# A change to a kernel

A Trainium2 kernel in raw Bass. Each change is traced through the code before it is run; then its result is given, and at the end why.

## The inputs

The reference program's inputs, by name, type and shape:

~~~text
x: float32 [2, 128, 64, 64]
L0_conv_qkv_w: float32 [2, 384, 128]
L0_conv_qkv_b: float32 [2, 384]
L0_conv_rpb: float32 [2, 4, 13, 13]
L0_conv_proj_w: float32 [2, 128, 128]
L0_conv_proj_b: float32 [2, 128]
L0_conv_ln_g: float32 [128]
L0_conv_ln_b: float32 [128]
L1_conv_norm_w: float32 [128]
L1_conv_norm_b: float32 [128]
L1_conv_in_proj_w: float32 [512, 128]
L1_conv_conv_w: float32 [256, 4]
L1_conv_conv_b: float32 [256]
L1_conv_x_proj_w: float32 [40, 256]
L1_conv_dt_proj_w: float32 [256, 8]
L1_conv_dt_proj_b: float32 [256]
L1_conv_A_log: float32 [256, 16]
L1_conv_D: float32 [256]
L1_conv_out_proj_w: float32 [128, 256]
L2_attn_Wq: float32 [128, 128]
L2_attn_Wk: float32 [128, 128]
L2_attn_Wv: float32 [128, 128]
L2_ffn_router_w: float32 [128, 8]
L2_ffn_router_b: float32 [8]
L2_ffn_expert_w: float32 [8, 128, 128]
L2_ffn_expert_b: float32 [8, 128]
L3_attn_w_attn: float32 [128, 384]
L3_attn_w_proj: float32 [128, 128]
L3_ffn_sigma: float32 [16]
L3_ffn_phi: float32 [4096, 16]
L3_ffn_M_u: float32 [4, 3, 128, 128]
L3_ffn_M_phi_plus: float32 [4, 16, 128, 128]
L3_ffn_M_phi_minus: float32 [4, 16, 128, 128]
L3_ffn_log_weights: float32 [4]
L3_ffn_gumbel: float32 [4]
~~~

## The kernel

This version passes the check below. Parts that the changes do not touch are left out, as marked.

~~~python
from contextlib import ExitStack
import numpy as np
import concourse.bass as bass
from concourse import mybir
F32 = mybir.dt.float32
BF16 = mybir.dt.bfloat16
U32 = mybir.dt.uint32
F32R = mybir.dt.float32r
ALU = mybir.AluOpType
ACT = mybir.ActivationFunctionType
AX = mybir.AxisListType.X
P = 128
BATCH = 2
HW = 64
T = HW * HW
TOK = BATCH * T
CH = 512
# ... lines 18 to 21 left out
TR, TC = 8, 16
# ... lines 23 to 26 left out
NK = 16
# ... lines 28 to 49 left out
BR, BC = WR + OFF_R, WC + OFF_C
RPB = 2 * KW - 1
PAD_R, PAD_C = TR - 1 + OFF_R - (KW - 1), TC - 1 + OFF_C - (KW - 1)
PR, PC = PAD_R + BR - OFF_R + KW - 1, PAD_C + BC - OFF_C + KW - 1
# ... lines 54 to 70 left out
class Memory:
# ... lines 72 to 81 left out
    def sb(self, name, shape, dt=F32):
        return self.ctx.enter_context(self.nc.sbuf_tensor(name, shape, dt))
    def ps(self, name, shape, dt=F32):
        return self.ctx.enter_context(self.nc.psum_tensor(name, shape, dt))
    def sem(self, name):
        self.sems.append(self.ctx.enter_context(self.nc.semaphore(name)))
        return self.sems[-1]
# ... lines 89 to 105 left out
        mm = Memory(nc, c)
        loaded, turned, made = mm.sem("const_loaded"), mm.sem("const_turned"), mm.sem("const_made")
# ... lines 108 to 128 left out
def layer_norm(nc, k, tag, src, dst, eps, gain=None, shift=None, add_to=None):
# ... lines 130 to 189 left out
def group_norm(nc, k, tag, src, dst):
    with ExitStack() as c:
# ... lines 192 to 195 left out
        part = m.sb(f"{tag}_part", [P, BATCH])
# ... lines 197 to 199 left out
        stat, meaned, step, varied, rooted, done = (m.sem(f"{tag}_s{n}") for n in range(6))
# ... lines 201 to 234 left out
SB = 4
# ... lines 236 to 238 left out
def causal_attention(nc, k, tag, heads, dv, scale, buffers, score_max, score_exp, feed, loads, out_of, keep=None):
    B = len(buffers)
    banks = 1 if keep else (SB * (dv + 1) + CH - 1) // CH
    with ExitStack() as c:
# ... lines 243 to 253 left out
        loaded = [m.sem(f"{tag}_loaded{u}") for u in range(B)]
# ... lines 255 to 265 left out
        stored = [m.sem(f"{tag}_stored{u}") for u in range(B)]
# ... lines 267 to 437 left out
def add_attention(nc, k, tag, image, X, ctx_out, w_out):
    with ExitStack() as c:
# ... lines 440 to 442 left out
        turned, copied, mixed, added = (m.sem(f"{tag}_{n}") for n in ("turned", "copied", "mixed", "added"))
# ... lines 444 to 468 left out
        def _(dve):
            for g in range(NSB):
                dve.wait_ge(mixed if w_out is not None else turned, g + 1)
                src = mix_ps if w_out is not None else turn_ps
# ... lines 473 to 479 left out
E_RING, M_RING, PW_RING, O_RING = 3, 2, 4, 4
# ... lines 481 to 507 left out
def split_qkv(nc, k, tag, XN, w, v_all, qk_dram):
    with ExitStack() as c:
# ... lines 510 to 512 left out
        part = [[m.sb(f"{tag}_part{u}{n}", [P, T], F32R) for n in range(2)] for u in range(2)]
        ready, high, low, v_ready, v_copied = (m.sem(f"{tag}_{n}") for n in ("ready", "high", "low", "v_ready", "v_copied"))
        stored = [m.sem(f"{tag}_stored{u}") for u in range(2)]
# ... lines 516 to 542 left out
        def _(dve):
# ... lines 544 to 548 left out
            for g in range(BATCH * NB):
                b = g // NB
                dve.wait_ge(v_ready, g + 1)
                src = v_ps[:, g % 2, :].rearrange("p (t h d) -> p h t d", t=4, h=NH3)
# ... lines 553 to 564 left out
def attention_pairs(nc, k, tag, scale, v_all, qk_dram, ctx_dram, den_dram):
    with ExitStack() as c:
# ... lines 567 to 575 left out
        rows = m.sb(f"{tag}_rows", [4 * SB, 2, P], F32R)
        loaded, placed = ([m.sem(f"{tag}_{n}{u}") for u in range(2)] for n in ("loaded", "placed"))
        stored = [m.sem(f"{tag}_stored{n}") for n in range(O_RING)]
# ... lines 579 to 591 left out
        def half(B):
# ... lines 593 to 636 left out
        def _(pe):
            def score(e):
                p, (s, j, q0) = e // STEPS3, work[e % STEPS3]
                B = p * NSB + s
# ... lines 641 to 677 left out
            def weigh(e):
                p, (s, j, q0) = e // STEPS3, work[e % STEPS3]
                B = p * NSB + s
# ... lines 681 to 698 left out
        def _(act):
            def copy_rows(B):
# ... lines 701 to 703 left out
                act.activation(rows[:, B % 2, :], exp_ps[0:4 * SB, turn_slot(B) % E_RING, 0:P], ACT.Copy).then_inc(drained, 1)
            def copy_out(B):
                act.wait_ge(used, BLOCK_END[B])
                if B >= O_RING:
                    act.wait_ge(stored[B % O_RING], 64 * (B // O_RING))
                r = half(B)
                act.activation(out[r:r + HB, B % O_RING, :], out_ps[r:r + HB, :], ACT.Copy).then_inc(emitted, 1)
# ... lines 711 to 726 left out
        def _(dve):
# ... lines 728 to 733 left out
            for n in range(TOTAL3):
# ... lines 735 to 738 left out
                if t == SB - 1 and ck == s:
                    B = p * NSB + s
# ... lines 741 to 747 left out
def add_heads(nc, tag, X, ctx_dram, den_dram, inv_dram, w_out):
    with ExitStack() as c:
# ... lines 750 to 753 left out
        den_loaded, inverted, inv_stored, divided, mixed, added = (
            m.sem(f"{tag}_{n}") for n in ("den_loaded", "inverted", "inv_stored", "divided", "mixed", "added"))
        loaded, inv_loaded = ([m.sem(f"{tag}_{n}{b}") for b in range(BATCH)] for n in ("loaded", "inv_loaded"))
# ... lines 757 to 771 left out
        def _(pe):
            for g in range(NCH):
# ... lines 774 to 776 left out
                pe.matmul(mix_ps[:, g % 2, :], w_out[:, :], ctx_out[:, g // NSB, g % NSB * CH:(g % NSB + 1) * CH], start=True, stop=True)\
                  .then_inc(mixed, 1)
        @block.gpsimd
        def _(pool):
            for b in range(BATCH):
                pool.wait_ge(loaded[b], 16)
                pool.wait_ge(inv_loaded[b], 16)
                for g in range(NSB):
                    at = slice(g * CH, (g + 1) * CH)
                    pool.tensor_tensor(ctx_out[:, b, at], ctx_out[:, b, at], inv[:, b, at], ALU.mult).then_inc(divided, 1)
        @block.vector
        def _(dve):
            dve.wait_ge(den_loaded, 16)
            dve.reciprocal(small[:, :, :], den[:, :, :]).then_inc(inverted, 1)
            for g in range(NCH):
                dve.wait_ge(mixed, g + 1)
                x = X[:, g * CH:(g + 1) * CH]
                dve.tensor_tensor(x, x, mix_ps[:, g % 2, :], ALU.add).then_inc(added, 1)
# ... lines 795 to 832 left out
def project_qkv(nc, k, tag, b, XN, w, q, kk, v):
    with ExitStack() as c:
        m = Memory(nc, c)
        ps = m.ps(f"{tag}_ps", [P, 4, CH])
        ready, high, low, copied_v = (m.sem(f"{tag}_{n}") for n in ("ready", "high", "low", "copied_v"))
# ... lines 838 to 840 left out
        def _(pe):
            for g in range(NB):
                if g:
                    pe.wait_ge(low, 2 * g)
                    pe.wait_ge(copied_v, g)
                at = slice(b * T + g * CH, b * T + (g + 1) * CH)
                for n in range(2):
                    pe.matmul(ps[:, n, :], w[:, n, :], XN[:, at], start=True, stop=True).then_inc(ready, 1)
# ... lines 849 to 851 left out
                mm.then_inc(ready, 1)
        @block.scalar
        def _(act):
            for g in range(NB):
                for n, dst in enumerate((q, kk)):
                    act.wait_ge(ready, 3 * g + n + 1)
                    act.activation(dst[0][:, g * CH:(g + 1) * CH], ps[:, n, :], ACT.Copy).then_inc(high, 1)
        @block.vector
        def _(dve):
            for g in range(NB):
                at = slice(g * CH, (g + 1) * CH)
                for n, dst in enumerate((q, kk)):
                    dve.wait_ge(high, 2 * g + n + 1)
                    dve.tensor_tensor(dst[1][:, at], ps[:, n, :], dst[0][:, at].bitcast(F32), ALU.subtract).then_inc(low, 1)
                dve.wait_ge(ready, 3 * g + 3)
# ... lines 867 to 869 left out
def experts_l2(nc, k, dram, X):
    with ExitStack() as c:
# ... lines 872 to 894 left out
        G = 8
# ... lines 896 to 905 left out
        taken, routed, expert_ready, step, e2_ready, gated, turned, gate_copied, biased, seeded, acc, mixed, flat, added = (
# ... lines 907 to 917 left out
        def _(pe):
            pe.sem_inc(expert_ready, G)
            with pe.Fori(0, TOK // (G * P)) as i:
                def experts(u):
                    pe.wait_ge(mixed, i * G + u + 1)
# ... lines 923 to 940 left out
                for u in range(G):
                    if u % 2 == 0:
                        pe.wait_ge(added, i * (G // 2) + u // 2 + 1)
                    pe.wait_ge(mixed, i * G + u + 3)
# ... lines 945 to 949 left out
        def _(act):
            act.sem_inc(flat, 2)
            with act.Fori(0, TOK // (G * P)) as i:
# ... lines 953 to 955 left out
                act.activation(gate_t[:, :], route_ps[0:G * NE, P:2 * P], ACT.Copy).then_inc(gate_copied, 1)
                for u in range(G):
                    act.wait_ge(biased, i * G + u + 1)
                    act.wait_ge(flat, i * G + u + 1)
                    act.activation(mix[:, u % 2, :], bias_ps[:, u % 2, 0:P], ACT.Copy).then_inc(seeded, 1)
        @block.vector
        def _(dve):
            dve.sem_inc(added, 1)
            dve.sem_inc(mixed, 2)
            with dve.Fori(0, TOK // (G * P)) as i:
# ... lines 966 to 1001 left out
                def add(n):
                    dve.wait_ge(flat, i * G + 2 * n + 4)
                    x = X[:, ds(i * G * P + n * 2 * P, 2 * P)]
                    dve.tensor_tensor(x, x, flat_ps[:, 0:2 * P], ALU.add).then_inc(added, 1)
                for u in range(G):
                    dve.wait_ge(expert_ready, i * G + u + 1 + G)
                    for e in range(NE):
# ... lines 1009 to 1012 left out
                        if e == 1:
                            dve.wait_ge(mixed, i * G + u + 2)
# ... lines 1015 to 1021 left out
                    dve.tensor_tensor(mix[:, u % 2, :], mix[:, u % 2, :], odd[:, :], ALU.add).then_inc(mixed, 1)
# ... lines 1023 to 1025 left out
HALF = T // 2
SUB = 64
NSUB = HALF // SUB
NF = NSUB
NQ = NF // 2
LAGS = 2 * SUB
KG = 4
NG = 2 * NK // KG
SPAN = (SUB + 1) * KG
FREQ = [f for p in range(1, NQ) for f in (p, NF - p)] + [NQ, 0]
def transforms():
    L, angle = np.arange(NSUB), np.pi / NF
    lag, src = np.zeros((NSUB, 2, NF, 3)), np.zeros((NSUB, 2, NF))
    for late in range(2):
        at = L + late
        for u, f in enumerate(FREQ):
            if u == NF - 1:
                lag[:, late, u, 0], lag[:, late, u, 2] = (-1.0) ** at, 1.0
            else:
                s, c = np.sin(angle * f * at), np.cos(angle * f * at)
                lag[:, late, u] = np.stack([s, c, -s], 1)
    lag[NSUB - 1, 1] = 0.0
    for u, f in enumerate(FREQ):
        last = u == NF - 1
        src[:, 0, u] = (-1.0) ** L if last else -np.sin(angle * f * L)
        src[:, 1, u] = 1.0 if last else np.cos(angle * f * L)
    back = np.zeros((NQ, NSUB, 2))
    for q in range(NQ - 1):
        back[q, :, 0], back[q, :, 1] = np.cos(angle * FREQ[2 * q] * L) / NF, -np.sin(angle * FREQ[2 * q] * L) / NF
    back[NQ - 1] = 0.5 / NF
    return {"c_lag_dft": lag.reshape(NSUB, 2, 3 * NF).astype(np.float32),
# ... lines 1057 to 1063 stand in the diff
    with ExitStack() as c:
        m = Memory(nc, c)
# ... lines 1066 to 1094 stand in the diff
            return ps[:, n, :].rearrange("p (g k o) -> p g o k", g=2, k=KG)[:, :, ::-1, :], at, slice(late * SUB, (late + 1) * SUB)
        @block.sync
# ... lines 1097 to 1126 stand in the diff
        where, wheref = m.sb("fw_where", [P, 8], U32), m.sb("fw_wheref", [P, 8])
        iota = m.sb("fw_iota", [P, 8])
        lw, gu, sig = m.sb("fw_lw", [P, 4]), m.sb("fw_gu", [P, 4]), m.sb("fw_sig", [P, NK])
        s1, s2 = m.sb("fw_s1", [P, NK]), m.sb("fw_s2", [P, NK])
        mats = m.sb("fw_mats", [P, 2, 4, NK, P])
        both = m.sb("fw_both", [P, 2, NK, P])
        mus = m.sb("fw_mus", [P, 4, 3, P])
        mats_loaded = [m.sem(f"fw_mats_loaded{n}") for n in range(2)]
        loaded, step, exped, rooted, rounded, split = (
            m.sem(f"fw_{n}") for n in ("loaded", "step", "exped", "rooted", "rounded", "split"))
        block = c.enter_context(nc.Block())
        EXPED, BOTH = 4, (25, 27)
        @block.sync
        def _(sp):
            sp.dma_start(lw[:, :], dram["L3_ffn_log_weights"].to_broadcast([P, 4])).then_inc(loaded, 16)
            sp.dma_start(gu[:, :], dram["L3_ffn_gumbel"].to_broadcast([P, 4])).then_inc(loaded, 16)
            sp.dma_start(sig[:, :], dram["L3_ffn_sigma"].to_broadcast([P, NK])).then_inc(loaded, 16)
            sp.dma_start(iota[:, :], dram["c_iota"]).then_inc(loaded, 16)
            sp.dma_start(back[:, :, :, :].rearrange("p q i c -> p (q i c)"), dram["c_back"].to_broadcast([P, NQ * NSUB * 2])).then_inc(loaded, 16)
            for n, name in enumerate(("L3_ffn_M_phi_plus", "L3_ffn_M_phi_minus")):
# ... lines 1147 to 1153 stand in the diff
            act.activation(s1[:, :], sig[:, :], ACT.Sqrt).then_inc(rooted, 1)
            act.wait_ge(rooted, 1)
            act.activation(s2[:, :], s1[:, :], ACT.Sqrt).then_inc(rooted, 1)
            act.wait_ge(step, EXPED)
            act.activation(small[:, 2, :], small[:, 1, :], ACT.Exp).then_inc(exped, 1)
            for a in range(2):
                act.wait_ge(step, BOTH[a])
                act.activation(nk[0][:, a, :, :], both[:, a, :, :], ACT.Copy).then_inc(rounded, 1)
        @block.vector
        def _(dve):
# ... lines 1164 to 1172 left out
            then(dve.tensor_tensor(logits[:, 0:4], lw[:, :], gu[:, :], ALU.add))
            then(dve.max(top, logits))
            then(dve.tensor_scalar(less, logits, top[:, 0:1], None, ALU.subtract))
            dve.wait_ge(exped, 1)
            then(dve.tensor_reduce(total, ex, AX, ALU.add))
            then(dve.reciprocal(inv, total))
            then(dve.tensor_scalar(soft, ex, inv, None, ALU.mult))
# ... lines 1180 to 1184 left out
            then(dve.tensor_tensor(wt, wt, soft, ALU.add))
            for r in range(4):
                last = dve.tensor_reduce(reach[:, r:r + 1], hot[:, 0:4 - r], AX, ALU.add)
            then(last)
            for r, (i0, i1) in enumerate(REACHED):
                last = dve.tensor_scalar(back[:, :, i0:i1, :], back[:, :, i0:i1, :], reach[:, r:r + 1], None, ALU.mult)
            then(last)
            for bank in range(2):
                dve.wait_ge(mats_loaded[bank], 64 if bank == 0 else 80)
                then(dve.tensor_scalar(mats[:, bank, 0, :, :], mats[:, bank, 0, :, :], wt[:, 0:1], None, ALU.mult))
                for i in range(1, 4):
                    then(dve.scalar_tensor_tensor(mats[:, bank, 0, :, :], mats[:, bank, i, :, :], wt[:, i:i + 1], mats[:, bank, 0, :, :],
                                                  ALU.mult, ALU.add))
            dve.wait_ge(rooted, 2)
            root = s2[:, :].unsqueeze(2).to_broadcast([P, NK, P])
            for a, op in enumerate((ALU.add, ALU.subtract)):
                then(dve.tensor_tensor(both[:, a, :, :], mats[:, 0, 0, :, :], mats[:, 1, 0, :, :], op))
                then(dve.tensor_tensor(both[:, a, :, :], both[:, a, :, :], root, ALU.mult))
                assert count[0] == BOTH[a]
            then(dve.tensor_scalar(mu[:, :, :], mus[:, 0, :, :], wt[:, 0:1], None, ALU.mult))
            for i in range(1, 4):
                then(dve.scalar_tensor_tensor(mu[:, :, :], mus[:, i, :, :], wt[:, i:i + 1], mu[:, :, :], ALU.mult, ALU.add))
            for a in range(2):
                dve.wait_ge(rounded, a + 1)
                dve.tensor_tensor(nk[1][:, a, :, :], both[:, a, :, :], nk[0][:, a, :, :].bitcast(F32), ALU.subtract).then_inc(split, 1)
REACHED = [(0, 4), (4, 8), (8, 16), (16, 32)]
# ... lines 1211 to 1217 stand in the diff
        ready, added, transposed, copied, table_loaded, transformed, taken = (
            m.sem(f"sf_{n}") for n in ("ready", "added", "transposed", "copied", "table_loaded", "transformed", "taken"))
        turned_stored = [m.sem(f"sf_turned_stored{n}") for n in range(UT)]
        sub_loaded = [m.sem(f"sf_sub_loaded{b}") for b in range(BATCH)]
        hat_stored = [m.sem(f"sf_hat_stored{n}") for n in range(UF)]
        block = c.enter_context(nc.Block())
        PIECES = QB * 8
        def where(n):
            return n % QB, n // QB
        @block.sync
        def _(sp):
            sp.dma_start(table[:, :], dram["c_src_dft"]).then_inc(table_loaded, 16)
            for g in range(NCH):
                b, j0 = g // (NCH // 2), g % (NCH // 2) * 4
                sp.wait_ge(copied, g + 1)
                sp.dma_start(u_time.ap()[b, j0:j0 + 4].rearrange("j r d -> r j d"), turned[:, g % UT, :, :]).then_inc(turned_stored[g % UT], 16)
                if g % (NCH // 2) == NCH // 2 - 1:
                    for n in range(UT):
                        sp.wait_ge(turned_stored[n], 16 * (g // UT + 1))
                    for h in range(2):
                        q = 2 * b + h
                        rows = u_time.ap()[b, :, h * SUB:(h + 1) * SUB, :].rearrange("j r d -> j (r d)")
                        sp.dma_start(u_sub[q * NSUB:(q + 1) * NSUB, :], rows).then_inc(sub_loaded[b], 16)
            for n in range(PIECES):
                q, ch = where(n)
                b, r0 = q // 2, q % 2 * (SUB // 2) + ch * 4
                sp.wait_ge(taken, n + 1)
                for h in range(2):
                    dst = u_freq.ap()[:, :, b, r0 + 2 * h:r0 + 2 * h + 2, :].rearrange("c f r d -> (c f) (r d)")
                    sp.dma_start(dst, u_hat[h * SUB:(h + 1) * SUB, n % UF, :]).then_inc(hat_stored[n % UF], 16)
            for n in range(UF):
                sp.wait_ge(hat_stored[n], 32 * (PIECES // UF))
        @block.tensor
        def _(pe):
            for g in range(NCH):
                if g >= 2:
                    pe.wait_ge(copied, g - 1)
# ... lines 1255 to 1257 left out
            for g in range(NCH):
# ... lines 1259 to 1265 left out
                mm.then_inc(ready, 1)
# ... lines 1267 to 1269 left out
            for n in range(PIECES):
                q, ch = where(n)
                rows = slice(q * NSUB, (q + 1) * NSUB)
                if n >= QB:
                    pe.wait_ge(taken, n - QB + 1)
                for h in range(2):
                    mm = pe.matmul(f_ps[h * SUB:(h + 1) * SUB, n % QB, :], table[rows, :], u_sub[rows, (2 * ch + h) * CH:(2 * ch + h + 1) * CH],
# ... lines 1277 to 1279 left out
        def _(act):
            for g in range(NCH):
                act.wait_ge(transposed, g + 1)
                if g >= UT:
                    act.wait_ge(turned_stored[g % UT], 16 * (g // UT))
                act.activation(turned[:, g % UT, :, :], t_ps[:, g % 2, :, :], ACT.Copy).then_inc(copied, 1)
            for n in range(PIECES):
                act.wait_ge(transformed, n + 1)
                if n >= UF:
                    act.wait_ge(hat_stored[n % UF], 32 * (n // UF))
                act.activation(u_hat[:, n % UF, :], f_ps[:, n % QB, :], ACT.Copy).then_inc(taken, 1)
        @block.vector
        def _(dve):
            for g in range(NCH):
                c8 = g % (NCH // 2)
                regime = 0 if c8 == 0 else 1 if c8 == 1 else 2 if c8 < 4 else 3
# ... lines 1296 to 1349 stand in the diff
                        late = KG if a == 1 and par == 1 else 0
# ... lines 1351 to 1357 stand in the diff
                f, g = G // NG, G % NG
                a, k0 = g // (NG // 2), g % (NG // 2) * KG
                if g == 0 and f >= 2:
                    if f % 2 == 0:
                        pe.wait_ge(y_taken, f // 2)
                    else:
                        pe.wait_ge(y_paired, 2 * (f // 2))
                pe.wait_ge(high, 4 * G + 4)
                out = y_ps[:, f % 2, :, :, :].rearrange("p b c t -> p (b c t)")
                for nn, wn in ((0, 0), (1, 0), (0, 1)):
                    if wn == 1:
                        pe.wait_ge(low, 4 * G + 4)
                    for j in range(KG):
                        mm = pe.matmul(out, nk[nn][:, a, k0 + j, :], w[wn][:, G % WB, j, :, :, :].rearrange("p b x a -> p (b x a)"),
                                       start=(g == 0 and j == 0 and nn + wn == 0), stop=(g == NG - 1 and j == KG - 1 and wn == 1))
                mm.then_inc(mixed, 1)
            lag_product(0)
            for G in range(GROUPS):
                if G + 1 < GROUPS:
                    lag_product(G + 1)
                mix(G)
        def pieces(G):
            a = G % NG // (NG // 2)
            for b in range(BATCH):
                for par in range(2):
                    yield 4 * G + 2 * b + par, b, 1 - (par ^ a)
        def w_of(n):
            return w_ps[:, n % WP, :].rearrange("p (x k) -> p k x", k=KG)
        @block.scalar
        def _(act):
            def take(f, dst):
                act.wait_ge(mixed, NG * (f + 1))
# ... lines 1390 to 1395 stand in the diff
                for n, b, par in pieces(G):
                    act.wait_ge(w_ready, n + 1)
# ... lines 1398 to 1403 stand in the diff
            X4 = X[:, :].rearrange("p (b i t) -> p b i t", b=BATCH, i=NSUB)
            def pair(q):
                dve.wait_ge(y_taken, q + 1)
                dve.wait_ge(mixed, NG * (2 * q + 2))
                if q:
                    dve.wait_ge(accumulated, 2 * NSUB * q)
                last = y_ps[:, 1, :, :, :]
                dve.tensor_tensor(y_sum[:, :, :, :], y_sb[:, :, :, :], last, ALU.add).then_inc(y_paired, 1)
                dve.tensor_tensor(y_diff[:, :, :, :], y_sb[:, :, :, :], last, ALU.subtract).then_inc(y_paired, 1)
            def accumulate(q, part, i):
                x = X4[:, :, i, ::-1]
                src = (y_sum, y_diff)[(i + part) % 2]
                n = 2 * NSUB * q + part * NSUB + i
                dve.wait_ge(y_paired, 2 * q + 2)
                if n >= NSUB:
                    dve.wait_ge(accumulated, n - NSUB + 1)
                dve.scalar_tensor_tensor(x, src[:, :, part, :], back[:, q, i, part:part + 1], x, ALU.mult, ALU.add).then_inc(accumulated, 1)
            todo = []
            for G in range(GROUPS):
                for n, b, par in pieces(G):
                    dve.wait_ge(high, n + 1)
                    dve.tensor_tensor(w[1][:, G % WB, :, b, :, par], w_of(n), w[0][:, G % WB, :, b, :, par].bitcast(F32), ALU.subtract)\
                       .then_inc(low, 1)
                    if n % 4 == 1 and G >= 17 and (G - 17) % (2 * NG) == 0:
                        q = (G - 17) // (2 * NG)
                        pair(q)
                    if G >= 18 or G == 17 and n % 4 >= 1:
                        at = n - (4 * 17 + 1)
                        accumulate(at // (2 * NSUB), at % (2 * NSUB) // NSUB, at % NSUB)
            done = 4 * GROUPS - (4 * 17 + 1)
            for at in range(done, 2 * NSUB * (NQ - 1)):
# ... lines 1435 to 1451 stand in the diff
RING, PROB_RING = 2, 4
def neighbourhood_l0(nc, k, dram, X):
    with ExitStack() as c:
        m = Memory(nc, c)
        ya, yb = m.sb("na_ya", [P, TOK]), m.sb("na_yb", [P, TOK])
        masks = m.sb("na_masks", [P, NMASK, KEYS], BF16)
        w = m.sb("na_w", [P, 2, 4 * P])
        bias = m.sb("na_bias", [P, 2, 4])
        ln = m.sb("na_ln", [P, 2])
# ... lines 1461 to 1476 left out
        group_norm(nc, k, "na_gn", X, ya)
        for layer in range(2):
            src, dst = (ya, yb) if layer == 0 else (yb, ya)
            neighbourhood(nc, k, f"na{layer}", layer, dram, src, dst, masks, w[:, layer, :], bias[:, layer, :])
        layer_norm(nc, k, "na_lnf", ya, ya, "eps5", gain=ln[:, 0:1], shift=ln[:, 1:2], add_to=X)
def neighbourhood(nc, k, tag, layer, dram, src, dst, masks, w, bias):
    with ExitStack() as c:
        m = Memory(nc, c)
        table = m.sb(f"{tag}_table", [P, NH0, BR, BC])
# ... lines 1486 to 1489 left out
        low = m.sb(f"{tag}_low", [P, RING])
# ... lines 1491 to 1503 left out
        G = NTILE * NH0
# ... lines 1505 to 1513 left out
        def _(sp):
            for a in range(TR):
                for h in range(NH0):
                    rows = bass.AP(tensor=dram["L0_rpb"].tensor, offset=((layer * NH0 + h) * PR + TR - 1 - a) * PC,
                                   ap=[[1, TC], [PC, BR], [1, BC]])
                    sp.dma_start(table[a * TC:(a + 1) * TC, h, :, :], rows).then_inc(table_loaded, 16)
            sp.wait_ge(table_loaded, 16 * TR * NH0)
        @block.gpsimd
        def _(pool):
            def image(b, at):
                for t in range(NTILE):
# ... lines 1525 to 1528 left out
                    pool.tensor_copy(q_in[:, t % RING, :].rearrange("p (r c) -> p r c", r=TR)[:, :, ::-1],
                                     view(src, b, gr * TR, TR, gc * TC, TC)).then_inc(taken, 1)
            images(pool, image)
        @block.tensor
        def _(pe):
            pe.sem_inc(qv_ready, RING)
            def image(b, at):
# ... lines 1536 to 1546 left out
                def score(g):
# ... lines 1548 to 1552 left out
                    rows = slice(h * D0, (h + 1) * D0)
# ... lines 1554 to 1591 left out
        def _(act):
# ... lines 1593 to 1596 left out
            def image(b, at):
# ... lines 1598 to 1601 left out
                for g in range(G + 6):
# ... lines 1603 to 1610 left out
                    if 2 <= g < G + 2:
                        act.wait_ge(turned, at(G, g - 1 + PROB_RING))
                        act.wait_ge(o_ready, at(G, g - 1))
                        act.activation(prob_t[:, g % RING, :], t_ps[0:KC, g % RING, 0:NKC * P], ACT.Copy).then_inc(t_copied, 1)
# ... lines 1615 to 1628 left out
        def _(dve):
# ... lines 1630 to 1634 left out
            def image(b, at):
# ... lines 1636 to 1643 left out
                for g in range(G + 1):
                    if g < G:
# ... lines 1646 to 1650 left out
                        dve.tensor_tensor_reduce(neg[:, g % RING, :].rearrange("p (r c) -> p r c", r=WR),
                                                 s_ps[:, g % RING, 0:KEYS].rearrange("p (r c) -> p r c", r=WR),
                                                 table[:, h, r0:r0 + WR, c0:c0 + WC], -1.0, -NEG * 1e8, ALU.add, ALU.min,
                                                 low[:, g % RING:g % RING + 1]).then_inc(s_read, 1)
                    if g:
# ... lines 1656 to 1660 left out
                        dve.tensor_scalar(prob[:, v % PROB_RING, :], prob[:, v % PROB_RING, :],
                                          recip[:, v % PROB_RING:v % PROB_RING + 1], None, ALU.mult).then_inc(normed, 1)
# ... lines 1663 to 1671 left out
def mamba_l1(nc, k, dram, X):
    with ExitStack() as c:
# ... lines 1674 to 1682 left out
        with ExitStack() as c2:
# ... lines 1684 to 1689 left out
            def _(sp):
                for dst, name in ((w_in, "L1_w_in"), (w_dt, "L1_w_dt"), (norm, "L1_norm")):
                    sp.dma_start(dst[:, :], dram[name]).then_inc(loaded, 16)
                for dst, name in ((w_x, "L1_w_x"), (w_out, "L1_w_out"), (cols, "L1_cols"), (a_log, "L1_a_log")):
                    sp.dma_start(dst[:, :, :], dram[name]).then_inc(loaded, 16)
# ... lines 1695 to 1703 left out
            def _(dve):
# ... lines 1705 to 1711 left out
                dve.tensor_scalar(a[:, :, :], a[:, :, :], -1.0, None, ALU.mult).then_inc(step, 1)
# ... lines 1713 to 1715 left out
def selective_scan(nc, k, X, XN, w_in, w_x, w_dt, w_out, cols, a, one, pick, dbl):
    with ExitStack() as c:
# ... lines 1718 to 1766 left out
        def _(pe):
            def into(rnd, first, ready):
                for n in range(2):
                    mm = pe.matmul(g_ps[:, n, :], w_in[:, (first + n) * P:(first + n + 1) * P], XN[:, rnd.tokens()],
                                   start=True, stop=True)
                    mm.then_inc(S[ready], 1)
# ... lines 1773 to 1824 left out
        def _(act):
            act.sem_inc(S["b_copied"], 1)
            act.sem_inc(S["added"], 1)
            def copy_x(rnd):
                act.wait_ge(S["haloed"], rnd.round(1, 1))
                for n in range(NHF):
                    act.wait_ge(S["xin_ready"], rnd.round(2, n + 1))
                    act.activation(xin[:, n, TAP:TAP + CH], g_ps[:, n, :], ACT.Copy).then_inc(S["xin_copied"], 1)
# ... lines 1833 to 1839 left out
            def copy_rows(rnd):
                act.wait_ge(S["rows_ready"], rnd.round(1, 1))
                act.activation(dbl[0:NROW, rnd.buf, :], g_ps[0:NROW, 0, :], ACT.Copy).then_inc(S["rows_copied"], 1)
# ... lines 1843 to 1860 left out
            def body(ch, rnd, tail_before):
                for s in range(UNITS):
                    n, half = s // 2, s % 2
# ... lines 1864 to 1877 left out
        def _(pool):
# ... lines 1879 to 1894 left out
            def body(ch, rnd):
                for s in range(UNITS):
                    n, half = s // 2, s % 2
# ... lines 1898 to 1906 left out
        def _(dve):
# ... lines 1908 to 1912 left out
            def taps(t):
                def step(rnd):
                    for n in range(NHF):
                        src = xin[:, n, t:t + CH]
# ... lines 1917 to 1988 left out
def build(nc, dram, out, stages=tuple(STAGES)):
    nc.disable_value_cache = True
    with ExitStack() as ctx:
        m = Memory(nc, ctx)
        k = load_constants(nc, m, dram)
        X = m.sb("X", [P, TOK])
# ... lines 1995 to 2004 left out
        with ExitStack() as c:
            stored = Memory(nc, c).sem("x_stored")
# ... lines 2007 to 2038 left out
def kernel(**inputs):
# ... lines 2040 to 2043 left out
    dram = {n: nc.dram_tensor(n, a.shape, mybir.dt.from_np(a.dtype), kind="ExternalInput").ap() for n, a in arrays.items()}
# ... lines 2045 to 2048 left out
~~~

## The check

Each version is built for the chip and then run in the instruction-level simulator with its race detector on. The run must end, and the outputs must be finite and agree with the reference within bounds. A version can fail by a data race, a semaphore race, a deadlock, NaN or inf, wrong values, a read of memory that it has not written, or a refusal by the build. The simulator fills memory that was never written with NaN and refuses most reads of bytes that still belong to an earlier tile.

## Change 1, to the kernel above

~~~diff
--- before.py
+++ after.py
@@ -1057,7 +1057,7 @@
             "c_src_dft": np.tile(src.reshape(1, NSUB, 2 * NF), (4, 1, 1)).reshape(P, 2 * NF).astype(np.float32),
             "c_back": back.reshape(1, -1).astype(np.float32)}
 def filters_l3(nc, k, dram, X):
-    spectra = nc.dram_tensor("stu_spectra", [2, NF, 3, NG, LAGS, KG], F32)
+    spectra = nc.dram_tensor("stu_spectra", [NF, 3, NG, LAGS, KG], F32)
     u_time = nc.dram_tensor("stu_u_time", [BATCH, NSUB, P, P], F32)
     u_freq = nc.dram_tensor("stu_u_freq", [2, NF, BATCH, SUB, 2 * P], F32)
     filter_spectra(nc, dram, spectra.ap())
@@ -1066,29 +1066,29 @@
         reach, mu = m.sb("stu_reach", [P, 4]), m.sb("stu_mu", [P, 3, P])
         back = m.sb("stu_back", [P, NQ, NSUB, 2])
         nk = [m.sb(f"stu_nk{n}", [P, 2, NK, P], F32R) for n in range(2)]
-        toep = [[m.sb(f"stu_toep{i}{n}", [P, NG, 2, SPAN], F32R) for n in range(2)] for i in range(1)]
-        toep_loaded = [m.sem(f"stu_toep_loaded{i}") for i in range(2)]
-        filter_inputs(nc, k, dram, spectra, toep, toep_loaded, reach, mu, back, nk)
+        toep_raw = m.sb("stu_toep_raw", [P, NG, 2, SPAN])
+        toep_loaded = [m.sem(f"stu_toep_loaded{n}") for n in range(2)]
+        filter_inputs(nc, k, dram, spectra, toep_raw, toep_loaded, reach, mu, back, nk)
         with ExitStack() as c2:
             XN = Memory(nc, c2).sb("stu_xn", [P, TOK])
             layer_norm(nc, k, "stu_ln", X, XN, "eps5")
             short_filter(nc, k, dram, X, XN, u_time, u_freq, reach, mu)
-        toep.append([m.sb(f"stu_toep1{n}", [P, NG, 2, SPAN], F32R) for n in range(2)])
-        long_filter(nc, k, X, spectra, u_freq, toep, toep_loaded, nk, back)
-def load_toeplitz(sp, spectra, u, dst, loaded):
-    for n in range(2):
-        for im in range(2):
-            for c in range(2):
-                rows = bass.AP(tensor=spectra, offset=((n * NF + u) * 3 + im + c) * NG * LAGS * KG,
-                               ap=[[KG, SUB], [LAGS * KG, NG], [1, SPAN]])
-                sp.dma_start(dst[n][im * SUB:(im + 1) * SUB, :, c, :].bitcast(F32), rows).then_inc(loaded, 16)
+        long_filter(nc, k, X, spectra, u_freq, toep_raw, toep_loaded, nk, back)
+def load_toeplitz(sp, spectra, f, half, dst, loaded):
+    g0, g1 = half * (NG // 2), (half + 1) * (NG // 2)
+    for im in range(2):
+        for c in range(2):
+            rows = bass.AP(tensor=spectra, offset=((f * 3 + im + c) * NG + g0) * LAGS * KG,
+                           ap=[[KG, SUB], [LAGS * KG, NG // 2], [1, SPAN]])
+            sp.dma_start(dst[im * SUB:(im + 1) * SUB, g0:g1, c, :], rows).then_inc(loaded[half], 16)
 def filter_spectra(nc, dram, spectra):
     with ExitStack() as c:
         m = Memory(nc, c)
         phi, table = m.sb("fs_phi", [NSUB, 2 * NK * SUB]), m.sb("fs_table", [NSUB, 2, 3 * NF])
-        part = [m.sb(f"fs_part{n}", [3 * NF, NG, LAGS, KG], F32R) for n in range(2)]
+        laid = m.sb("fs_laid", [3 * NF, NG, LAGS, KG])
         ps = m.ps("fs_ps", [3 * NF, 8, CH])
-        loaded, ready, high, low, stored = (m.sem(f"fs_{n}") for n in ("loaded", "ready", "high", "low", "stored"))
+        loaded, ready, stored = m.sem("fs_loaded"), m.sem("fs_ready"), m.sem("fs_stored")
+        copied = [m.sem(f"fs_copied{late}") for late in range(2)]
         block = c.enter_context(nc.Block())
         def piece(n):
             late, at = n // 4, n % 4 * 2
@@ -1097,30 +1097,31 @@
         def _(sp):
             sp.dma_start(table[:, :, :], dram["c_lag_dft"]).then_inc(loaded, 16)
             sp.dma_start(phi[:, :], dram["L3_ffn_phi"]).then_inc(loaded, 16)
-            for n, done in ((0, high), (1, low)):
-                for g in range(0, NG, 2):
-                    sp.wait_ge(done, 4 + g // 2 + 1)
-                    sp.dma_start(spectra[n, :, :, g:g + 2].rearrange("f s g l k -> (f s) g (l k)"),
-                                 part[n][:, g:g + 2, :, :].rearrange("p g l k -> p g (l k)").bitcast(F32)).then_inc(stored, 16)
-            sp.wait_ge(stored, 16 * NG)
+            for g in range(0, NG, 2):
+                for late in range(2):
+                    sp.wait_ge(copied[late], g // 2 + 1)
+                sp.dma_start(spectra[:, :, g:g + 2].rearrange("f s g l k -> (f s) g (l k)"),
+                             laid[:, g:g + 2, :, :].rearrange("p g l k -> p g (l k)")).then_inc(stored, 16)
+            sp.wait_ge(stored, 16 * NG // 2)
         @block.tensor
         def _(pe):
             pe.wait_ge(loaded, 32)
-            for n in range(8):
-                pe.matmul(ps[:, n, :], table[:, n // 4, :], phi[:, n % 4 * CH:(n % 4 + 1) * CH], start=True, stop=True).then_inc(ready, 1)
+            for g in range(4):
+                for late in range(2):
+                    pe.matmul(ps[:, late * 4 + g, :], table[:, late, :], phi[:, g * CH:(g + 1) * CH], start=True, stop=True).then_inc(ready, 1)
         @block.scalar
         def _(act):
-            for n in range(8):
+            for n in range(0, 4):
                 src, g, at = piece(n)
-                act.wait_ge(ready, n + 1)
-                act.activation(part[0][:, g:g + 2, at, :], src, ACT.Copy).then_inc(high, 1)
+                act.wait_ge(ready, 2 * n + 1)
+                act.activation(laid[:, g:g + 2, at, :], src, ACT.Copy).then_inc(copied[0], 1)
         @block.vector
         def _(dve):
-            for n in range(8):
+            for n in range(4, 8):
                 src, g, at = piece(n)
-                dve.wait_ge(high, n + 1)
-                dve.tensor_tensor(part[1][:, g:g + 2, at, :], src, part[0][:, g:g + 2, at, :].bitcast(F32), ALU.subtract).then_inc(low, 1)
-def filter_inputs(nc, k, dram, spectra, toep, toep_loaded, reach, mu, back, nk):
+                dve.wait_ge(ready, 2 * (n - 4) + 2)
+                dve.tensor_copy(laid[:, g:g + 2, at, :], src).then_inc(copied[1], 1)
+def filter_inputs(nc, k, dram, spectra, toep_raw, toep_loaded, reach, mu, back, nk):
     with ExitStack() as c:
         m = Memory(nc, c)
         small = m.sb("fw_small", [P, 12, 8])
@@ -1147,7 +1148,8 @@
                 for i in range(4):
                     sp.dma_start(mats[:, n, i, :, :], dram[name][i].rearrange("k d e -> d k e")).then_inc(mats_loaded[n], 16)
             sp.dma_start(mus[:, :, :, :], dram["L3_ffn_M_u"].rearrange("i j d e -> d i j e")).then_inc(mats_loaded[1], 16)
-            load_toeplitz(sp, spectra, 0, toep[0], toep_loaded[0])
+            for half in range(2):
+                load_toeplitz(sp, spectra, 0, half, toep_raw, toep_loaded)
         @block.scalar
         def _(act):
             act.wait_ge(loaded, 80)
@@ -1211,7 +1213,7 @@
 def short_filter(nc, k, dram, X, XN, u_time, u_freq, reach, mu):
     with ExitStack() as c:
         m = Memory(nc, c)
-        UT, UF, QB = 4, 8, 4
+        UT, UF, QB = 4, 4, 4
         ps, t_ps, f_ps = m.ps("sf_ps", [P, 2, CH]), m.ps("sf_t_ps", [P, 2, 4, P]), m.ps("sf_f_ps", [P, QB, CH])
         turned, u_sub, u_hat = m.sb("sf_turned", [P, UT, 4, P]), m.sb("sf_u_sub", [P, SUB * P]), m.sb("sf_u_hat", [P, UF, CH])
         table = m.sb("sf_table", [P, 2 * NF])
@@ -1296,54 +1298,61 @@
                 x = X[:, g * CH:(g + 1) * CH]
                 dve.wait_ge(ready, g + 1)
                 dve.scalar_tensor_tensor(x, ps[:, g % 2, :], reach[:, regime:regime + 1], x, ALU.mult, ALU.add).then_inc(added, 1)
-def long_filter(nc, k, X, spectra, u_freq, toep, toep_loaded, nk, back):
+def long_filter(nc, k, X, spectra, u_freq, toep_raw, toep_loaded, nk, back):
     with ExitStack() as c:
         m = Memory(nc, c)
         WB, WP = 2, 6
-        u_raw = m.sb("lf_u_raw", [P, 2, BATCH, 2, P])
+        toep = [m.sb(f"lf_toep{n}", [P, 2, NG, 2, SPAN], F32R) for n in range(2)]
+        u_raw = m.sb("lf_u_raw", [P, BATCH, 2, P])
         u = [m.sb(f"lf_u{n}", [P, 2, BATCH, 2, P], F32R) for n in range(2)]
         w = [m.sb(f"lf_w{n}", [P, WB, KG, BATCH, 2 * SUB, 2], F32R) for n in range(2)]
         y_sb, y_sum, y_diff = (m.sb(f"lf_y_{n}", [P, BATCH, 2, P]) for n in ("sb", "sum", "diff"))
-        y_mix = m.sb("lf_y_mix", [P, 6, BATCH, P])
+        y_mix = m.sb("lf_y_mix", [P, 4, BATCH, P])
         y_last = m.sb("lf_y_last", [P, BATCH, 2, P])
         w_ps, y_ps = m.ps("lf_w_ps", [P, WP, CH]), m.ps("lf_y_ps", [P, 2, BATCH, 2, P])
-        u_loaded = [m.sem(f"lf_u_loaded{i}") for i in range(2)]
-        u_high, u_low, w_ready, high, low, mixed, y_taken, y_paired, accumulated, blended = (
-            m.sem(f"lf_{n}") for n in ("u_high", "u_low", "w_ready", "high", "low", "mixed", "y_taken", "y_paired", "accumulated", "blended"))
+        u_loaded = m.sem("lf_u_loaded")
+        t_high, t_low, u_high, u_low, w_ready, high, low, mixed, y_taken, y_paired, accumulated, blended = (
+            m.sem(f"lf_{n}") for n in ("t_high", "t_low", "u_high", "u_low", "w_ready", "high", "low", "mixed", "y_taken", "y_paired", "accumulated", "blended"))
         block = c.enter_context(nc.Block())
         GROUPS = NF * NG
         @block.sync
         def _(sp):
             def load_u(f):
                 for im in range(2):
-                    sp.dma_start(u_raw[im * SUB:(im + 1) * SUB, f % 2, :, :, :].rearrange("p b a d -> p b (a d)"),
-                                 u_freq.ap()[im, f].rearrange("b r d -> r b d")).then_inc(u_loaded[f % 2], 16)
+                    sp.dma_start(u_raw[im * SUB:(im + 1) * SUB, :, :, :].rearrange("p b a d -> p b (a d)"),
+                                 u_freq.ap()[im, f].rearrange("b r d -> r b d")).then_inc(u_loaded, 16)
             load_u(0)
-            load_u(1)
-            load_toeplitz(sp, spectra, 1, toep[1], toep_loaded[1])
-            for f in range(2, NF):
-                sp.wait_ge(u_low, f - 1)
+            for f in range(1, NF):
+                for half in range(2):
+                    sp.wait_ge(t_low, NG * (f - 1) + (half + 1) * (NG // 2))
+                    load_toeplitz(sp, spectra, f, half, toep_raw, toep_loaded)
+                sp.wait_ge(u_low, f)
                 load_u(f)
-                sp.wait_ge(w_ready, 4 * NG * (f - 1))
-                load_toeplitz(sp, spectra, f, toep[f % 2], toep_loaded[f % 2])
         @block.gpsimd
         def _(pool):
-            for f in range(NF):
+            def split_u(f):
                 i = f % 2
-                pool.wait_ge(u_loaded[i], 32 * (f // 2 + 1))
+                pool.wait_ge(u_loaded, 32 * (f + 1))
                 if f >= 2:
                     pool.wait_ge(w_ready, 4 * NG * (f - 1))
-                pool.tensor_copy(u[0][:, i, :, :, :], u_raw[:, i, :, :, :]).then_inc(u_high, 1)
+                pool.tensor_copy(u[0][:, i, :, :, :], u_raw[:, :, :, :]).then_inc(u_high, 1)
                 pool.wait_ge(u_high, f + 1)
-                pool.tensor_tensor(u[1][:, i, :, :, :], u_raw[:, i, :, :, :], u[0][:, i, :, :, :].bitcast(F32), ALU.subtract).then_inc(u_low, 1)
+                pool.tensor_tensor(u[1][:, i, :, :, :], u_raw[:, :, :, :], u[0][:, i, :, :, :].bitcast(F32), ALU.subtract).then_inc(u_low, 1)
+            for f in range(NF):
+                for g in range(NG):
+                    if g == 0 and f == 0 or g == NG // 2 and f + 1 < NF:
+                        split_u(f + (g > 0))
+                    pool.wait_ge(t_high, NG * f + g + 1)
+                    pool.tensor_tensor(toep[1][:, f % 2, g, :, :], toep_raw[:, g, :, :], toep[0][:, f % 2, g, :, :].bitcast(F32), ALU.subtract)\
+                        .then_inc(t_low, 1)
         @block.tensor
         def _(pe):
             def lag_product(G):
                 f, g = G // NG, G % NG
                 i, a = f % 2, g // (NG // 2)
                 if g == 0:
-                    pe.wait_ge(toep_loaded[i], 128 * (f // 2 + 1))
                     pe.wait_ge(u_low, f + 1)
+                pe.wait_ge(t_low, G + 1)
                 for b in range(BATCH):
                     for par in range(2):
                         n = 4 * G + 2 * b + par
@@ -1351,7 +1360,7 @@
                         if n >= WP:
                             pe.wait_ge(low, n - WP + 1)
                         for un, tn in ((0, 0), (0, 1), (1, 0)):
-                            mm = pe.matmul(w_ps[:, n % WP, :], u[un][:, i, b, par, :], toep[i][tn][:, g, :, late:late + SUB * KG],
+                            mm = pe.matmul(w_ps[:, n % WP, :], u[un][:, i, b, par, :], toep[tn][:, i, g, :, late:late + SUB * KG],
                                            start=(un + tn == 0), stop=(un == 1))
                         mm.then_inc(w_ready, 1)
             def mix(G):
@@ -1390,6 +1399,14 @@
                 if f >= 2 and f < NF - 1:
                     act.wait_ge(y_paired, f)
                 act.activation(dst[:, :, :, :], y_ps[:, f % 2, :, :, :], ACT.Copy).then_inc(y_taken, 1)
+            def round_toeplitz(G):
+                f, g = G // NG, G % NG
+                act.wait_ge(toep_loaded[g // (NG // 2)], 64 * (f + 1))
+                if f >= 2:
+                    act.wait_ge(w_ready, 4 * (G - 2 * NG + 1))
+                act.activation(toep[0][:, f % 2, g, :, :], toep_raw[:, g, :, :], ACT.Copy).then_inc(t_high, 1)
+            for G in range(NG):
+                round_toeplitz(G)
             for G in range(GROUPS):
                 if G >= WB:
                     act.wait_ge(mixed, G - WB + 1)
@@ -1398,6 +1415,8 @@
                     act.activation(w[0][:, G % WB, :, b, :, par], w_of(n), ACT.Copy).then_inc(high, 1)
                     if n % 4 == 0 and G >= 9 and (G - 9) % (2 * NG) == 0:
                         take((G - 9) // NG, y_sb)
+                if G + NG < GROUPS:
+                    round_toeplitz(G + NG)
             take(NF - 1, y_last)
         @block.vector
         def _(dve):
@@ -1435,17 +1454,18 @@
                 accumulate(at // (2 * NSUB), at % (2 * NSUB) // NSUB, at % NSUB)
             dve.wait_ge(y_taken, NQ + 1)
             low_f, high_f = y_last[:, :, 1, :], y_last[:, :, 0, :]
-            dve.tensor_tensor(y_mix[:, 0, :, :], low_f, high_f, ALU.add).then_inc(blended, 1)
-            dve.tensor_tensor(y_mix[:, 1, :, :], low_f, high_f, ALU.subtract).then_inc(blended, 1)
+            dve.wait_ge(accumulated, 2 * NSUB * (NQ - 1))
+            dve.tensor_tensor(y_sum[:, :, 0, :], low_f, high_f, ALU.add).then_inc(blended, 1)
+            dve.tensor_tensor(y_sum[:, :, 1, :], low_f, high_f, ALU.subtract).then_inc(blended, 1)
             for t, (base, part, sign) in enumerate(((0, 0, 2.0), (1, 1, -2.0), (0, 0, -2.0), (1, 1, 2.0))):
                 dve.wait_ge(blended, base + 1)
-                dve.scalar_tensor_tensor(y_mix[:, 2 + t, :, :], y_sb[:, :, part, :], sign, y_mix[:, base, :, :],
+                dve.scalar_tensor_tensor(y_mix[:, t, :, :], y_sb[:, :, part, :], sign, y_sum[:, :, base, :],
                                          ALU.mult, ALU.add).then_inc(blended, 1)
             for i in range(NSUB):
                 x = X4[:, :, i, ::-1]
                 dve.wait_ge(blended, 3 + i % 4)
                 dve.wait_ge(accumulated, 2 * NSUB * (NQ - 1) - NSUB + i + 1)
-                dve.scalar_tensor_tensor(x, y_mix[:, 2 + i % 4, :, :], back[:, NQ - 1, i, 0:1], x, ALU.mult, ALU.add).then_inc(accumulated, 1)
+                dve.scalar_tensor_tensor(x, y_mix[:, i % 4, :, :], back[:, NQ - 1, i, 0:1], x, ALU.mult, ALU.add).then_inc(accumulated, 1)
 NTILE = (HW // TR) * (HW // TC)
 KEYS = WR * WC
 NKC = 3
~~~

### Trace

1. The diff, in order.
 - `filters_l3`: `spectra` loses its leading 2. `toep_raw` replaces the first `toep` pair. `toep_loaded` is now indexed by half.
 - `load_toeplitz`: takes `f, half`, issues four DMAs of NG // 2 groups each, and increments `loaded[half]`.
 - `filter_spectra`: one fp32 `laid` replaces the two `part` tiles. `copied[0]` is raised by ScalarE and `copied[1]` by VectorE. The matmul order changes.
 - `filter_inputs`: loads both halves for f = 0.
 - `short_filter`: UF goes from 8 to 4.
 - `long_filter`, storage: `toep` holds two slots, `u_raw` has one slot, `y_mix` has 4 planes, `u_loaded` is one semaphore, and `t_high`/`t_low` are new.
 - `long_filter`, queues: the sync, gpsimd, tensor and scalar loops change.
 - VectorE tail: the blend bases move into `y_sum`, behind a new wait.

2. Constants. HALF = 2048, so NSUB = NF = 32, NQ = 16, LAGS = 128, KG = 4, NG = 8 and SPAN = 260. GROUPS = 256.

3. `filter_spectra`: does each copy wait for its own matmul? For g = 0..3 PE writes bank g and then bank 4 + g, so `ready` is 2g + 1 after the first and 2g + 2 after the second. ScalarE waits `2 * n + 1` for bank n, which gives 1, 3, 5, 7. VectorE waits `2 * (n - 4) + 2` for bank n, which gives 2, 4, 6, 8. The Trainium skill's TensorE page says matmuls complete in program order, so each count names its own bank. The eight banks differ, so ScalarE and VectorE never share one. Pieces n and n + 4 fill lags 0–63 and 64–127 of the same two groups. The store for g waits both `copied` semaphores at g // 2 + 1 and so reads written bytes. Four stores give 64, and `16 * NG // 2` is 64. This hunk closes.

4. `load_toeplitz` addressing. The offset `((f * 3 + im + c) * NG + g0) * LAGS * KG` matches [NF, 3, NG, LAGS, KG]. The largest lag element of one group is 63 * 4 + 259 = 511, inside 128 * 4 = 512. The largest `im + c` is 2, so the access stays in bounds. Each call adds 4 * 16 = 64 to `loaded[half]`, and ScalarE waits `64 * (f + 1)`. The counts agree.

5. `short_filter` with UF = 4. PIECES is 32. Slot n % 4 is rewritten for n ≥ 4 after `hat_stored[n % UF]` reaches 32 * (n // 4), which covers two DMAs of 16 per earlier use. The final wait is 32 * 8 = 256, equal to eight uses per slot.

6. Space in `long_filter`, in bytes per partition.
 - Outer tiles: X 32768, `nk` 32768, `back` 4096, `reach` and `mu` 1552, `toep_raw` 16640.
 - `long_filter`: `toep` 66560, `u_raw` 2048, `u` 8192, `w` 32768, `y_sb`/`y_sum`/`y_diff` 6144, `y_mix` 4096, `y_last` 2048.
 - The sum is 209680, against about 208 KiB usable, leaving about 3,100 for the constants. Their sizes are in left-out lines, so no refusal can be shown here.

7. The new operands. ScalarE copies fp32 `toep_raw` into F32R `toep[0]`. GpSimd subtracts SBUF operands only and never touches PSUM. Both are legal by engine and memory.

8. ScalarE's rounding against reuse. `round_toeplitz(G)` for f ≥ 2 overwrites slot f % 2, group g, after `w_ready >= 4 * (G - 2 * NG + 1)`, which says that all four products of group G − 16 are done. The GpSimd read of that `toep[0]` group preceded them, since PE waited `t_low` at G − 15. The later GpSimd write to `toep[1]` waits `t_high`, so it is covered too. No slot is overwritten early.

9. Raw tile reuse. The load of f, half h waits `t_low >= NG * (f - 1) + (h + 1) * 4`. GpSimd's `t_low` subtraction is the last reader of a raw group, and ScalarE's read preceded it through `t_high`. For f = 1 the two waits are 4 and 8. As a hazard check this closes.

10. Can the sync queue and the GpSimd queue both get through f = 1? The sync loop is, in order:
 - `sp.wait_ge(t_low, NG * (f - 1) + (half + 1) * (NG // 2))` for half 0 and then half 1, each followed by its loads;
 - `sp.wait_ge(u_low, f)`, then `load_u(f)`.
 So `load_u(1)` stands behind `t_low >= 8`.

11. GpSimd at f = 0:
 - At g = 0 it runs `split_u(0)`, which waits `u_loaded >= 32`. The `load_u(0)` before the loop supplies exactly 32, and `u_low` becomes 1.
 - Groups 0 to 3 each wait `t_high` at 1 to 4. ScalarE supplies these from the first Toeplitz loads, so `t_low` becomes 4.
 - At g = 4 the condition `g == NG // 2 and f + 1 < NF` holds (4 == 4, 1 < 32), and `split_u(f + (g > 0))` is `split_u(1)`. Its first instruction is `pool.wait_ge(u_loaded, 32 * (f + 1))`, that is 64. It stands before group 4's subtraction.

12. Does anything else supply the missing counts? `u_loaded` is incremented only in `load_u`, and just `load_u(0)` has been issued, so it stays at 32. `t_low` is incremented only by the GpSimd subtraction, which stands at 4. The sync queue passes half 0 (4 ≥ 4), issues its loads, and then waits for 8. GpSimd waits for `u_loaded` 64, and that increment lies behind the sync wait. Each waits on the other, whatever the timing.

13. The other queues at that moment. ScalarE finishes its eight initial roundings from loads issued in `filter_inputs`. PE computes groups 0 to 3 (16 products) and stops in `lag_product(4)` at `pe.wait_ge(t_low, G + 1)`, which is 5. ScalarE and VectorE then starve on `w_ready` and `high`. None of them increments `t_low` or `u_loaded`, so nothing breaks the cycle.

14. A middle trip shows the same order. At f = 5, g = 4, GpSimd would need `u_loaded` 32 * 7 for `split_u(6)`, while sync for f = 6 needs `t_low` 48 first and GpSimd would have 44. The cycle belongs to the loop's shape, not only to the first trip.

15. The VectorE tail. `y_sum` is overwritten after `accumulated >= 2 * 32 * 15 = 960`, so every accumulation that reads `y_sum` is complete. `blended` reaches 2 after the bases and 3 to 6 after the four planes, which matches `3 + i % 4` and the index `y_mix[:, i % 4]`. This part closes, though it is never reached.

16. Weighing. Space is tight but not shown to overflow. The stages before `long_filter` are ordered by counts that agree, and no earlier race was found. The stall of step 12 holds on every schedule: sync needs `t_low` 8 before `load_u(1)`, while GpSimd needs `load_u(1)` before group 4 can raise `t_low` past 4. The forecast is a deadlock in `long_filter` during the first frequency.

Verdict before the run: it deadlocks (chance of passing: 3 in 100).

### Result

The version deadlocked.

~~~text
DeadlockException: Deadlock detected!
simulate(): machine quiescent with 32 timeline(s) still parked — deadlock:
  core 0 I-71450: parked on SemWait { wait: SyncWait { sync_type: semaphore, id: 208, ant_name: Some("lf_t_low"), wait_mode: sem_ge_imm, wait_value: Some(8), wait_reg: None }, receive_overhead_ns: 0 }
  core 0 I-71862: parked on SemWait { wait: SyncWait { sync_type: semaphore, id: 210, ant_name: Some("lf_u_loaded"), wait_mode: sem_ge_imm, wait_value: Some(64), wait_reg: None }, receive_overhead_ns: 35 }
  core 0 I-72627: parked on SemWait { wait: SyncWait { sync_type: semaphore, id: 208, ant_name: Some("lf_t_low"), wait_mode: sem_ge_imm, wait_value: Some(5), wait_reg: None }, receive_overhead_ns: 12 }
  core 0 I-80575: parked on SemWait { wait: SyncWait { sync_type: semaphore, id: 218, ant_name: Some("lf_w_ready"), wait_mode: sem_ge_imm, wait_value: Some(17), wait_reg: None }, receive_overhead_ns: 8 }
[cut]
~~~

## Trying a fix

Step 12 found this cycle: sync is parked on `lf_t_low` 8, GpSimd on `lf_u_loaded` 64, PE on `lf_t_low` 5 and ScalarE on `lf_w_ready` 17. Issuing `load_u(f)` before the Toeplitz waits breaks it; `u_low >= f` still guards the one `u_raw` slot.

~~~diff
--- before.py
+++ after.py
@@ -1324,9 +1324,9 @@
             load_u(0)
             for f in range(1, NF):
+                sp.wait_ge(u_low, f)
+                load_u(f)
                 for half in range(2):
                     sp.wait_ge(t_low, NG * (f - 1) + (half + 1) * (NG // 2))
                     load_toeplitz(sp, spectra, f, half, toep_raw, toep_loaded)
-                sp.wait_ge(u_low, f)
-                load_u(f)
         @block.gpsimd
         def _(pool):
~~~

`split_u(f - 1)` precedes the groups of f - 1, so `u_low >= f` needs no load issued later. `split_u(f)` then finds 32 * (f + 1), and its `w_ready` wait names only products through f - 2, whose Toeplitz groups are already split. Counts, space and slots stay as they were. The remaining risk is a fault later in `long_filter` that the first stall hid; the traced counts make that unlikely. Chance of passing: 90 in 100.

The patched version passed the check.

The cycle itself holds only sync and GpSimd; PE and ScalarE starve behind it, as step 13 traced. The pass confirms that the sync queue now gets through all 32 frequencies, and no later stall showed; the patched version was not run on a chip. It cures the fault and adds no order: reaching `t_low` 8 * (f - 1) + 4 already implied `u_low` f. One raw slot and the split halves stay. Placing `load_u(f)` between the two halves should also do. The change's other hunks were not tested alone.

## Why change 1 failed

The deciding orders stand in the code, and each queue stops at its first unmet wait. Before the change `u_raw` had two slots, `load_u(0)` and `load_u(1)` were issued before any wait, and each later `load_u(f)` stood behind `u_low` f - 1 and earlier `w_ready` waits, none of which needed that load. The change put `load_u(f)` behind `t_low` 8 * f, which does need it. The Trainium skill's page on hangs names an unsatisfiable set of semaphore waits as a cause, so a chip would hang too (not run).

The trace in hindsight. The forecast was right. Steps 10 to 12 decided it, by following the sync and GpSimd queues in program order and then looking for any other source of the two counts.

Recounting the sum of step 6 (209680) and the counts of step 14 (224, 48, 44) gives the same values.

Step 6 left the constants open because their lines are left out. The build reached simulation, so the failing version did fit. The pass of the patched version leaves no fault reported in the parts that steps 3 to 5, 7 to 9 and 15 closed.

To carry over. When a change takes away a buffer slot or moves a queue's loads or waits, list each queue's waits in program order and check that no load stands behind a count that can be reached only after that load has arrived.
